# A change to a kernel

A Trainium2 kernel in raw Bass. Each change is traced through the code before it is run; then its result is given, and at the end why.

## The inputs

From the reference program:

~~~python
kernel_name = 'mk_adj_resnorm_d2_adj_r2_86e014'
~~~

The reference program's inputs, by name, type and shape:

~~~text
x: float32 [16, 512, 256]
adj: int32 [16, 512, 512]
L0_gnn_attn_w: float32 [3, 512]
L0_gnn_attn_b: float32 [3]
L0_gnn_W1: float32 [3, 256, 1024]
L0_gnn_b1: float32 [3, 1024]
L0_gnn_W2: float32 [3, 1024, 256]
L0_gnn_b2: float32 [3, 256]
L0_gnn_g1: float32 [3, 256]
L0_gnn_beta1: float32 [3, 256]
L0_gnn_g2: float32 [3, 256]
L0_gnn_beta2: float32 [3, 256]
L1_gnn_W: float32 [256, 256]
L1_gnn_a: float32 [512, 1]
~~~

## The kernel

This version passes the check below.

~~~python
import concourse.bass as bass
from concourse import mybir
from contextlib import ExitStack
B, N, D, F = 16, 512, 256, 1024
FFN_LAYERS = 3
LAST = FFN_LAYERS
LAYERS = FFN_LAYERS + 1
P = 128
NT = N // P
DT = D // P
FT = F // P
EPS = 1e-5
SLOPE = 0.2
MASKED = 9e15
TOP = 16
STREAMS = LAYERS
ORDER = (2, 1, 0, 3)
ROUNDS = B + LAYERS - 1
SLOTS = ROUNDS * LAYERS
HIDDEN = 3
BODY = STREAMS * LAYERS
FIRST_STEP = -3
LOOP_FIRST = (LAYERS - 1) * LAYERS + 1
LOOP_COUNT = (SLOTS - LAYERS * (LAYERS - 1) - 3 - LOOP_FIRST) // BODY
def slot(j):
    if not 0 <= j < SLOTS:
        return None
    layer = ORDER[j % LAYERS]
    b = j // LAYERS - layer
    return (layer, b) if 0 <= b < B else None
def is_ffn(j):
    return slot(j) is not None and slot(j)[0] < FFN_LAYERS
def is_last(j):
    return slot(j) is not None and slot(j)[0] == LAST
def is_skip(j):
    return slot(j) is not None and slot(j)[0] == FFN_LAYERS - 1
def is_first(j):
    return slot(j) is not None and slot(j)[0] == 0
def is_any(j):
    return slot(j) is not None
def before(kind, j):
    return sum(1 for m in range(max(0, min(j, SLOTS))) if kind(m))
def hidden(k, f):
    return (FT * before(is_ffn, k) + f) % HIDDEN
def scores_at(k):
    return (4, 5) if is_last(k + 1) else (6, 7)
class Step:
    def __init__(self, k, turn=None):
        self.k, self.turn = k, turn
    def count(self, kind, j, per, extra=0):
        c = per * before(kind, j) + extra
        if self.turn is None:
            return c
        return self.turn * (per * (before(kind, LOOP_FIRST + BODY) - before(kind, LOOP_FIRST))) + c
    def batch(self, j):
        b = slot(j)[1]
        return b if self.turn is None else self.turn * STREAMS + b
def run_steps(engine, step):
    for k in range(FIRST_STEP, LOOP_FIRST):
        step(Step(k))
    with engine.Fori(0, LOOP_COUNT) as turn:
        for k in range(LOOP_FIRST, LOOP_FIRST + BODY):
            step(Step(k, turn))
    for k in range(LOOP_FIRST + LOOP_COUNT * BODY, SLOTS + 1):
        step(Step(k))
def gnn_kernel(nc, x, adj, attn_w, attn_b, W1, b1, W2, b2, g1, beta1, g2, beta2, W, a, out):
    f32, f32r, bf16, i32 = (mybir.dt.float32, mybir.dt.float32r, mybir.dt.bfloat16, mybir.dt.int32)
    ALU = mybir.AluOpType
    ACT = mybir.ActivationFunctionType
    x_v = x.rearrange("b (t p) d -> b p t d", p=P)
    out_v = out.rearrange("b (t p) d -> b p t d", p=P)
    adj_v = adj.rearrange("b (t p) j -> b p t j", p=P)
    ctx = ExitStack()
    with ctx:
        def sb(name, shape, dt=f32):
            return ctx.enter_context(nc.sbuf_tensor(name, shape, dt))
        def bank(name):
            return ctx.enter_context(nc.psum_tensor(name, [P, 512], f32))
        def sem(name):
            return ctx.enter_context(nc.semaphore(name))
        w1h = sb("w1h", [P, FFN_LAYERS, DT, F], f32r)
        w1l = sb("w1l", [P, FFN_LAYERS, DT, F], f32r)
        w2h = sb("w2h", [P, FFN_LAYERS, FT, D], f32r)
        w2l = sb("w2l", [P, FFN_LAYERS, FT, D], f32r)
        wg = sb("wg", [P, DT, D])
        attn_b_w = sb("attn_b_w", [P, FFN_LAYERS, 2, D])
        a_b = sb("a_b", [P, 2, D])
        b2_b = sb("b2_b", [P, FFN_LAYERS, D])
        g1_b = sb("g1_b", [P, FFN_LAYERS, D])
        beta1_b = sb("beta1_b", [P, FFN_LAYERS, D])
        g2_b = sb("g2_b", [P, FFN_LAYERS, D])
        beta2_b = sb("beta2_b", [P, FFN_LAYERS, D])
        attn_bias = sb("attn_bias", [P, FFN_LAYERS])
        b1_col = sb("b1_col", [P, FFN_LAYERS * FT])
        ident = sb("ident", [P, P])
        minus_half = sb("minus_half", [P, NT])
        waited = sb("waited", [P, NT])
        feat = [sb(f"feat{q}", [P, NT, D]) for q in range(STREAMS)]
        mask = [sb(f"mask{q}", [P, NT, N], bf16) for q in range(STREAMS)]
        wh = sb("wh", [P, NT, D])
        prob = [sb(f"prob{i}", [P, NT, N]) for i in range(2)]
        small = sb("small", [P, N])
        hid = [sb(f"hid{i}", [P, NT, D]) for i in range(2)]
        hTh = sb("hTh", [P, DT, N], f32r)
        hTl = sb("hTl", [P, DT, N], f32r)
        gf = sb("gf", [P, 2, N])
        gh = sb("gh", [P, HIDDEN, N], f32r)
        gl = sb("gl", [P, 2, N], f32r)
        dot = sb("dot", [P, 2, 2, NT])
        source = sb("source", [P, 2, NT])
        carrier = sb("carrier", [P, NT])
        low = sb("low", [P, 2, NT])
        den = sb("den", [P, 2, NT])
        rden = sb("rden", [P, NT])
        top = sb("top", [P, 2, TOP])
        stats = {n: sb(f"stats_{n}", [P, NT, 6]) for n in ("att", "fin", "ffn", "skip")}
        mom = {n: sb(f"mom_{n}", [P, NT, 2]) for n in ("att", "fin", "ffn", "skip")}
        veps = {n: sb(f"veps_{n}", [P, NT]) for n in ("att", "fin", "ffn", "skip")}
        rstd = {n: sb(f"rstd_{n}", [P, NT]) for n in ("att", "fin", "ffn", "skip")}
        tb = [bank(f"tb{i}") for i in range(2)]
        fb = [bank(f"fb{i}") for i in range(2)]
        yb = [bank(f"yb{i}") for i in range(2)]
        ab = [bank(f"ab{i}") for i in range(2)]
        sj = tb[0]
        consts_loaded = sem("consts_loaded")
        ident_ready = sem("ident_ready")
        weights_in = [sem(f"weights_in{i}") for i in range(2)]
        weights_hi = sem("weights_hi")
        weights_lo = sem("weights_lo")
        x_loaded = sem("x_loaded")
        adj_loaded = sem("adj_loaded")
        diag_loaded = sem("diag_loaded")
        skip_added = sem("skip_added")
        stored = sem("stored")
        hT_out = sem("hT_out")
        pT_out = sem("pT_out")
        agg_out = sem("agg_out")
        sj_out = sem("sj_out")
        up_out = sem("up_out")
        down_out = sem("down_out")
        xT_out = sem("xT_out")
        wh_out = sem("wh_out")
        hTh_done = sem("hTh_done")
        pT_copied = sem("pT_copied")
        small_done = sem("small_done")
        relu_done = sem("relu_done")
        exp_done = sem("exp_done")
        gelu_done = sem("gelu_done")
        xT_copied = sem("xT_copied")
        wh_copied = sem("wh_copied")
        elu_exp = sem("elu_exp")
        hTl_done = sem("hTl_done")
        gl_done = sem("gl_done")
        dots_done = sem("dots_done")
        masked_done = sem("masked_done")
        cut_done = sem("cut_done")
        elu_in = sem("elu_in")
        ab_read = sem("ab_read")
        att_var = sem("att_var")
        att_norm = sem("att_norm")
        fin_sum = sem("fin_sum")
        fin_var = sem("fin_var")
        fin_norm = sem("fin_norm")
        ffn_sum = sem("ffn_sum")
        ffn_var = sem("ffn_var")
        ffn_norm = sem("ffn_norm")
        skip_var = sem("skip_var")
        skip_norm = sem("skip_norm")
        mask_made = sem("mask_made")
        diag_made = sem("diag_made")
        score_made = sem("score_made")
        plus_b2 = sem("plus_b2")
        att_rstd = sem("att_rstd")
        fin_rstd = sem("fin_rstd")
        ffn_rstd = sem("ffn_rstd")
        skip_rstd = sem("skip_rstd")
        def stream(j):
            return slot(j)[1] % STREAMS
        chunks = []
        for l in range(FFN_LAYERS):
            for d in range(DT):
                chunks.append((W1[l].rearrange("(d p) n -> p d n", p=P)[:, d, :],
                               w1h[:, l, d, :], w1l[:, l, d, :]))
            for h in range(2):
                rows = slice(h * FT // 2, (h + 1) * FT // 2)
                chunks.append((W2[l].rearrange("(f p) n -> p f n", p=P)[:, rows, :],
                               w2h[:, l, rows, :].rearrange("p f n -> p (f n)"),
                               w2l[:, l, rows, :].rearrange("p f n -> p (f n)")))
        def staged(c):
            return hid[c % 2][:, :, :].rearrange("p t d -> p (t d)")
        def load_views():
            yield wg[:, :, :], W.rearrange("(d p) n -> p d n", p=P)
            yield attn_b_w[:, :, :, :].rearrange("p l s d -> p (l s d)"), attn_w.rearrange("l d -> (l d)")
            yield a_b[:, :, :].rearrange("p s d -> p (s d)"), a.rearrange("d o -> (d o)")
            for dst, src in ((b2_b, b2), (g1_b, g1), (beta1_b, beta1), (g2_b, g2), (beta2_b, beta2)):
                yield dst[:, :, :].rearrange("p l d -> p (l d)"), src.rearrange("l d -> (l d)")
            yield attn_bias[:, :], attn_b
        N_CONSTS = 10
        block = ctx.enter_context(nc.Block())
        @block.sync
        def _(sp):
            for n, (dst, src) in enumerate(load_views()):
                if n:
                    src = src.partition_broadcast(P)
                sp.dma_start(dst, src).then_inc(consts_loaded, 16)
            with nc.allow_non_contiguous_dma(reason="one small load of a bias, turned"):
                sp.dma_start(b1_col[:, :], b1.rearrange("l (f p) -> p (l f)", p=P)).then_inc(consts_loaded, 16)
            for c, (src, hi, lo) in enumerate(chunks):
                if c >= 2:
                    sp.wait_ge(weights_lo, c - 1)
                dst = staged(c)
                if len(src.shape) == 3:
                    dst = dst.rearrange("p (f n) -> p f n", n=D)
                sp.dma_start(dst, src).then_inc(weights_in[c % 2], 16)
            def step(s):
                k = s.k
                j = k + 3
                if is_first(j):
                    if is_last(k):
                        sp.wait_ge(fin_sum, s.count(is_last, k + 1, 1))
                    elif before(is_first, j):
                        sp.wait_ge(dots_done, s.count(is_any, j - 3, 1))
                    sp.dma_start(feat[stream(j)][:, :, :], x_v[s.batch(j)]).then_inc(x_loaded, 16)
                if is_last(k - 1):
                    sp.wait_ge(fin_norm, s.count(is_last, k, 1))
                    sp.dma_start(out_v[s.batch(k - 1)], wh[:, :, :]).then_inc(stored, 16)
            run_steps(sp, step)
            sp.wait_ge(stored, 16 * B)
        @block.gpsimd
        def _(pool):
            g = nc.gpsimd
            g.memset(ident[:, :], 0.0).then_inc(ident_ready, 1)
            g.memset(minus_half[:, :], -0.5).then_inc(ident_ready, 1)
            pool.wait_ge(ident_ready, 2)
            g.affine_select(out=ident[:, :], in_=ident[:, :], compare_op=ALU.not_equal, fill=1.0,
                            base=0, pattern=[[-1, P]], channel_multiplier=1).then_inc(ident_ready, 1)
            pool.wait_ge(ident_ready, 3)
            pool.wait_ge(consts_loaded, 16 * N_CONSTS)
            def power(kind):
                return g.tensor_tensor(rstd[kind][:, :], veps[kind][:, :], minus_half[:, :], ALU.pow)
            def may_wait():
                g.tensor_tensor(waited[:, :], minus_half[:, :], minus_half[:, :], ALU.mult)
                pool.drain()
            def load_adjacency(s, j):
                if is_first(j):
                    if before(is_any, j - 2):
                        pool.wait_ge(masked_done, s.count(is_any, j - 2, NT))
                        may_wait()
                    g.dma_start(mask[stream(j)][:, :, :], adj_v[s.batch(j)]).then_inc(adj_loaded, 16)
                if is_last(j):
                    pool.wait_ge(masked_done, s.count(is_any, j - 6, NT))
                    may_wait()
                    for t in range(NT):
                        cols = slice(t * P, (t + 1) * P)
                        g.dma_start(mask[stream(j)][:, t, cols], adj_v[s.batch(j)][:, t, cols])\
                         .then_inc(diag_loaded, 16)
            def masks(s, j, t):
                if is_first(j):
                    if t == 0:
                        pool.wait_ge(adj_loaded, s.count(is_first, j + 1, 16))
                        may_wait()
                    tile = mask[stream(j)][:, t, :]
                    g.tensor_scalar(tile, tile, 0.0, -MASKED, ALU.is_le, ALU.mult)
                    pool.drain()
                    diag = mask[stream(j)][:, t, t * P:(t + 1) * P]
                    g.affine_select(out=diag, in_=diag, compare_op=ALU.not_equal, fill=0.0, base=0,
                                    pattern=[[-1, P]], channel_multiplier=1).then_inc(mask_made, 1)
                if is_last(j):
                    if t == 0:
                        pool.wait_ge(diag_loaded, s.count(is_last, j + 1, 16 * NT))
                        may_wait()
                    diag = mask[stream(j)][:, t, t * P:(t + 1) * P]
                    g.tensor_scalar(diag, diag, 0.0, -MASKED, ALU.is_le, ALU.mult).then_inc(diag_made, 1)
            def score_sum(s, j, t):
                pool.wait_ge(relu_done, s.count(is_any, j, NT, t + 1))
                p = prob[j % 2][:, t, :]
                g.tensor_tensor(p, p, small[:, :], ALU.add).then_inc(score_made, 1)
            def step(s):
                k = s.k
                if is_ffn(k):
                    l = slot(k)[0]
                    pool.wait_ge(hT_out, s.count(is_ffn, k + 1, DT))
                    h = hid[k % 2][:, :, :]
                    bias = b2_b[:, l:l + 1, :].to_broadcast([P, NT, D])
                    g.tensor_tensor(h, h, bias, ALU.add).then_inc(plus_b2, 1)
                if is_last(k - 1):
                    pool.wait_ge(fin_var, s.count(is_last, k, 1))
                    power("fin").then_inc(fin_rstd, 1)
                if is_skip(k - 2):
                    pool.wait_ge(skip_var, s.count(is_skip, k - 1, 1))
                    power("skip").then_inc(skip_rstd, 1)
                if is_ffn(k - 1):
                    pool.wait_ge(ffn_var, s.count(is_ffn, k, 1))
                    power("ffn").then_inc(ffn_rstd, 1)
                load_adjacency(s, k + 4)
                if is_skip(k - 1):
                    pool.wait_ge(ffn_norm, s.count(is_ffn, k, 1))
                    may_wait()
                    g.dma_start(feat[stream(k - 1)][:, :, :], x_v[s.batch(k - 1)], accum_op=ALU.add)\
                     .then_inc(skip_added, 16)
                masks(s, k + 3, 0)
                masks(s, k + 3, 1)
                if is_ffn(k + 1):
                    pool.wait_ge(att_var, s.count(is_ffn, k + 2, 1))
                    power("att").then_inc(att_rstd, 1)
                masks(s, k + 3, 2)
                masks(s, k + 3, 3)
                if is_any(k + 2):
                    for t in range(NT):
                        score_sum(s, k + 2, t)
            run_steps(pool, step)
        @block.scalar
        def _(act):
            ac = nc.scalar
            for c, (src, hi, lo) in enumerate(chunks):
                act.wait_ge(weights_in[c % 2], 16 * (c // 2 + 1))
                ac.activation(hi, staged(c), ACT.Copy).then_inc(weights_hi, 1)
            act.wait_ge(consts_loaded, 16 * N_CONSTS)
            def exponentials(s, j, t):
                act.wait_ge(masked_done, s.count(is_any, j, NT, t + 1))
                p = prob[j % 2][:, t, :]
                ac.activation(p, p, ACT.Exp, bias=low[:, j % 2, t:t + 1], scale=-1.0,
                              accum_out=den[:, j % 2, t:t + 1]).then_inc(exp_done, 1)
            def copy_pT(s, j, t):
                act.wait_ge(pT_out, s.count(is_any, j, NT, t + 1))
                bank = tb[1] if is_last(j) else tb[t % 2]
                ac.activation(prob[j % 2][:, t, :], bank[:, :], ACT.Copy).then_inc(pT_copied, 1)
            def source_scores(s, j, t):
                if t == 0:
                    act.wait_ge(sj_out, s.count(is_any, j + 1, 1))
                    if before(is_any, j):
                        act.wait_ge(score_made, s.count(is_any, j, NT))
                    ac.activation(small[:, :], sj[:, :], ACT.Copy, scale=SLOPE).then_inc(small_done, 1)
                    act.wait_ge(small_done, s.count(is_any, j + 1, 1))
                ac.activation(prob[j % 2][:, t, :], small[:, :], ACT.Relu, bias=source[:, j % 2, t:t + 1],
                              scale=(1.0 - SLOPE) / SLOPE).then_inc(relu_done, 1)
            def step(s):
                k = s.k
                for f in range(FT):
                    if is_ffn(k):
                        l = slot(k)[0]
                        act.wait_ge(up_out, s.count(is_ffn, k, FT, f + 1))
                        if f >= HIDDEN or before(is_ffn, k):
                            act.wait_ge(down_out, s.count(is_ffn, k, FT, f + 1 - HIDDEN))
                        if f >= 2 or before(is_ffn, k):
                            act.wait_ge(gl_done, s.count(is_ffn, k, FT, f - 1))
                        b, i = b1_col[:, l * FT + f:l * FT + f + 1], hidden(k, f)
                        ac.activation(gh[:, i, :], fb[f % 2][:, :], ACT.Gelu, bias=b)
                        ac.activation(gf[:, f % 2, :], fb[f % 2][:, :], ACT.Gelu, bias=b).then_inc(gelu_done, 1)
                    if is_any(k + 1) and f == 1 and not is_last(k):
                        for t in range(NT):
                            exponentials(s, k + 1, t)
                    if is_ffn(k + 1):
                        if f == 1:
                            copy_pT(s, k + 1, 0)
                            copy_pT(s, k + 1, 1)
                        if f in (2, 3):
                            copy_pT(s, k + 1, f)
                        if f == 6:
                            for d in range(DT):
                                act.wait_ge(hT_out, s.count(is_ffn, k + 1, DT, d + 1))
                                ac.activation(hTh[:, d, :], tb[d][:, :], ACT.Copy).then_inc(hTh_done, 1)
                    if is_last(k) and f == 1:
                        act.wait_ge(elu_in, s.count(is_last, k + 1, 1))
                        ac.activation(wh[:, :, :], wh[:, :, :], ACT.Exp).then_inc(elu_exp, 1)
                    if is_last(k + 1) and f >= 6:
                        copy_pT(s, k + 1, f - 6)
                    if is_any(k + 2) and f in scores_at(k):
                        n = f - scores_at(k)[0]
                        source_scores(s, k + 2, 2 * n)
                        source_scores(s, k + 2, 2 * n + 1)
                if is_last(k + 1):
                    if is_any(k + 2):
                        for t in range(NT):
                            exponentials(s, k + 2, t)
                    copy_pT(s, k + 1, 2)
                    copy_pT(s, k + 1, 3)
                j = k + 3
                if is_last(j):
                    for d in range(DT):
                        act.wait_ge(xT_out, s.count(is_last, j, DT, d + 1))
                        ac.activation(prob[j % 2][:, d, :], tb[d][:, :], ACT.Copy).then_inc(xT_copied, 1)
                    if before(is_last, j):
                        act.wait_ge(stored, s.count(is_last, j, 16))
                    for h in range(2):
                        act.wait_ge(wh_out, s.count(is_last, j, 2, h + 1))
                        rows = wh[:, 2 * h:2 * h + 2, :].rearrange("p t d -> p (t d)")
                        ac.activation(rows, ab[h][:, :], ACT.Copy).then_inc(wh_copied, 1)
            run_steps(act, step)
        @block.vector
        def _(dve):
            v = nc.vector
            for c, (src, hi, lo) in enumerate(chunks):
                dve.wait_ge(weights_hi, c + 1)
                v.tensor_tensor(lo, staged(c), hi.bitcast(f32), ALU.subtract).then_inc(weights_lo, 1)
            dve.wait_ge(consts_loaded, 16 * N_CONSTS)
            def moments(kind, rows, done):
                dve.drain()
                for t in range(NT):
                    v.bn_aggr(mom[kind][:, t, :], stats[kind][:, t, :])
                dve.drain()
                v.tensor_scalar(veps[kind][:, :], mom[kind][:, :, 1], EPS, None, ALU.add).then_inc(done, 1)
            def variance(kind, rows, done):
                dve.drain()
                for t in range(NT):
                    v.bn_stats(stats[kind][:, t, :], rows[:, t, :])
                moments(kind, rows, done)
            def centre(kind, rows, gamma):
                for t in range(NT):
                    v.scalar_tensor_tensor(out=rows[:, t, :], in0=rows[:, t, :], scalar=mom[kind][:, t, 0:1],
                                           in1=gamma, op0=ALU.subtract, op1=ALU.mult)
                dve.drain()
            def scale(kind, rows, dst, beta, done):
                for t in range(NT):
                    last = v.scalar_tensor_tensor(out=dst[:, t, :], in0=rows[:, t, :], scalar=rstd[kind][:, t:t + 1],
                                                  in1=beta, op0=ALU.mult, op1=ALU.add)
                last.then_inc(done, 1)
            def normalise(kind, rows, dst, done):
                for t in range(NT):
                    last = v.tensor_scalar(dst[:, t, :], rows[:, t, :], mom[kind][:, t, 0:1],
                                           rstd[kind][:, t:t + 1], ALU.subtract, ALU.mult)
                last.then_inc(done, 1)
            def cut(s, j, t):
                p, rest = prob[j % 2][:, t, :], ab[1][:, :]
                dve.wait_ge(exp_done, s.count(is_any, j, NT, t + 1))
                v.tensor_copy(carrier[:, t:t + 1], minus_half[:, t:t + 1])
                v.max(top[:, t % 2, 0:8], p)
                dve.drain()
                v.match_replace(rest, top[:, t % 2, 0:8], p, -1.0)
                dve.drain()
                v.max(top[:, t % 2, 8:16], rest)
                dve.drain()
                v.scalar_tensor_tensor(out=p, in0=p, scalar=top[:, t % 2, TOP - 1:TOP], in1=p,
                                       op0=ALU.is_ge, op1=ALU.mult).then_inc(cut_done, 1)
            def masked_scores(s, j, t):
                dve.wait_ge(score_made, s.count(is_any, j, NT, t + 1))
                if t == 0:
                    dve.wait_ge(mask_made, s.count(is_first, j + 1, NT))
                    if before(is_last, j + 1):
                        dve.wait_ge(diag_made, s.count(is_last, j + 1, NT))
                v.tensor_copy(carrier[:, t:t + 1], minus_half[:, t:t + 1])
                p = prob[j % 2][:, t, :]
                v.tensor_tensor_reduce(out=p, in0=p, in1=mask[stream(j)][:, t, :], scale=-1.0, scalar=3e38, op0=ALU.add,
                                       op1=ALU.min, accum_out=low[:, j % 2, t:t + 1]).then_inc(masked_done, 1)
            def dots(s, j, n):
                l = slot(j)[0]
                if l == LAST:
                    rows, vec = wh, a_b[:, n, :]
                    dve.wait_ge(wh_copied, s.count(is_last, j + 1, 2))
                else:
                    rows, vec = feat[stream(j)], attn_b_w[:, l, n, :]
                    if l == 0:
                        dve.wait_ge(x_loaded, s.count(is_first, j + 1, 16))
                for t in range(NT):
                    v.tensor_tensor_reduce(out=prob[j % 2][:, 2 * n + t // 2, t % 2 * D:(t % 2 + 1) * D],
                                           in0=rows[:, t, :], in1=vec, scale=1.0, scalar=0.0, op0=ALU.mult,
                                           op1=ALU.add, accum_out=dot[:, j % 2, n, t:t + 1])
                if n == 1:
                    dve.drain()
                    bias = 0.0 if l == LAST else attn_bias[:, l:l + 1]
                    v.tensor_scalar(source[:, j % 2, :], dot[:, j % 2, 0, :], bias, 1.0 - SLOPE,
                                    ALU.add, ALU.mult).then_inc(dots_done, 1)
            def attended(s, j, h):
                q, rows = stream(j), hid[j % 2]
                if h == 0:
                    dve.drain()
                    dve.wait_ge(exp_done, s.count(is_any, j + 1, NT))
                    v.reciprocal(rden[:, :], den[:, j % 2, :])
                    dve.drain()
                dve.wait_ge(agg_out, s.count(is_any, j, NT, 2 * h + 2))
                for t in (2 * h, 2 * h + 1):
                    got = ab[h][:, (t % 2) * D:(t % 2 + 1) * D]
                    if is_last(j):
                        last = v.tensor_scalar(rows[:, t, :], got, rden[:, t:t + 1], None, ALU.mult)
                    else:
                        last = v.scalar_tensor_tensor(out=rows[:, t, :], in0=got, scalar=rden[:, t:t + 1],
                                                      in1=feat[q][:, t, :], op0=ALU.mult, op1=ALU.add)
                last.then_inc(ab_read, 1)
                if not is_last(j):
                    dve.drain()
                    for t in (2 * h, 2 * h + 1):
                        v.bn_stats(stats["att"][:, t, :], rows[:, t, :])
            def step(s):
                k = s.k
                for f in range(FT):
                    if is_ffn(k):
                        dve.wait_ge(gelu_done, s.count(is_ffn, k, FT, f + 1))
                        if f >= 2 or before(is_ffn, k):
                            dve.wait_ge(down_out, s.count(is_ffn, k, FT, f - 1))
                        high = gh[:, hidden(k, f), :].bitcast(f32)
                        v.tensor_tensor(gl[:, f % 2, :], gf[:, f % 2, :], high, ALU.subtract)\
                         .then_inc(gl_done, 1)
                    if is_any(k + 1) and f < 2 and not is_last(k):
                        masked_scores(s, k + 1, 2 * f)
                        masked_scores(s, k + 1, 2 * f + 1)
                    if f == 0:
                        if is_ffn(k - 1):
                            h = hid[(k - 1) % 2]
                            dve.wait_ge(down_out, s.count(is_ffn, k, FT))
                            dve.wait_ge(plus_b2, s.count(is_ffn, k, 1))
                            for i in range(2):
                                rows = h[:, 2 * i:2 * i + 2, :].rearrange("p t d -> p (t d)")
                                v.tensor_tensor(rows, yb[i][:, :], rows, ALU.add).then_inc(ffn_sum, 1)
                        if is_last(k):
                            attended(s, k, 0)
                            attended(s, k, 1)
                            dve.drain()
                            v.tensor_scalar(wh[:, :, :], hid[k % 2][:, :, :], 0.0, None, ALU.min).then_inc(elu_in, 1)
                    if f == 1:
                        if is_ffn(k - 1):
                            variance("ffn", hid[(k - 1) % 2], ffn_var)
                        if is_last(k - 1):
                            dve.wait_ge(fin_rstd, s.count(is_last, k, 1))
                            normalise("fin", hid[(k - 1) % 2], wh, fin_norm)
                    if f == 2 and is_ffn(k - 1):
                        l, h = slot(k - 1)[0], hid[(k - 1) % 2]
                        centre("ffn", h, g2_b[:, l, :])
                        dve.wait_ge(ffn_rstd, s.count(is_ffn, k, 1))
                        scale("ffn", h, feat[stream(k - 1)], beta2_b[:, l, :], ffn_norm)
                        dve.drain()
                    if is_ffn(k + 1):
                        l, h = slot(k + 1)[0], hid[(k + 1) % 2]
                        if f == 3:
                            attended(s, k + 1, 0)
                        if f == 4:
                            attended(s, k + 1, 1)
                            moments("att", h, att_var)
                            centre("att", h, g1_b[:, l, :])
                        if f == 5:
                            dve.wait_ge(att_rstd, s.count(is_ffn, k + 2, 1))
                            scale("att", h, h, beta1_b[:, l, :], att_norm)
                        if f == 6:
                            for d in range(DT):
                                dve.wait_ge(hTh_done, s.count(is_ffn, k + 1, DT, d + 1))
                                v.tensor_tensor(hTl[:, d, :], tb[d][:, :], hTh[:, d, :].bitcast(f32), ALU.subtract)\
                                 .then_inc(hTl_done, 1)
                    if is_any(k + 2) and f in ((2, 3) if is_last(k + 1) else (3, 5)):
                        dots(s, k + 2, f // 3 if is_last(k + 1) else (f - 3) // 2)
                    if is_last(k + 1):
                        if 4 <= f:
                            cut(s, k + 1, f - 4)
                        if f in (6, 7) and is_any(k + 2):
                            masked_scores(s, k + 2, 2 * (f - 6))
                            masked_scores(s, k + 2, 2 * (f - 6) + 1)
                    if f == 6 and is_skip(k - 1):
                        q = stream(k - 1)
                        dve.wait_ge(skip_added, s.count(is_skip, k, 16))
                        v.tensor_copy(carrier[:, :], minus_half[:, :])
                        variance("skip", feat[q], skip_var)
                    if f == 5 and is_last(k):
                        h = hid[k % 2]
                        dve.wait_ge(elu_exp, s.count(is_last, k + 1, 1))
                        v.scalar_tensor_tensor(out=wh[:, :, :], in0=wh[:, :, :], scalar=-1.0,
                                               in1=feat[stream(k)][:, :, :], op0=ALU.add, op1=ALU.add)
                        dve.drain()
                        v.scalar_tensor_tensor(out=h[:, :, :], in0=h[:, :, :], scalar=0.0, in1=wh[:, :, :],
                                               op0=ALU.max, op1=ALU.add).then_inc(fin_sum, 1)
                    if f == 6 and is_last(k):
                        variance("fin", hid[k % 2], fin_var)
                    if f == 7 and is_skip(k - 3):
                        q = stream(k - 3)
                        dve.wait_ge(skip_rstd, s.count(is_skip, k - 2, 1))
                        normalise("skip", feat[q], feat[q], skip_norm)
            run_steps(dve, step)
        @block.tensor
        def _(pe):
            te = nc.tensor
            pe.wait_ge(ident_ready, 3)
            pe.wait_ge(consts_loaded, 16 * N_CONSTS)
            pe.wait_ge(weights_lo, len(chunks))
            def transpose4(dst, tiles):
                for n, tile in enumerate(tiles):
                    last = te.transpose(dst[:, n * P:(n + 1) * P], tile, ident[:, :])
                return last
            def targets(s, j):
                pe.wait_ge(dots_done, s.count(is_any, j + 1, 1))
                if is_ffn(j - 1):
                    pe.wait_ge(hTh_done, s.count(is_ffn, j - 1, DT, 1))
                    pe.wait_ge(hTl_done, s.count(is_ffn, j - 1, DT, 1))
                transpose4(sj, [dot[:, j % 2, 1, t:t + 1].to_broadcast([P, P]) for t in range(NT)])\
                    .then_inc(sj_out, 1)
            def turn(s, j, t):
                if is_last(j):
                    pe.wait_ge(cut_done, s.count(is_last, j, NT, t + 1))
                    if t:
                        pe.wait_ge(pT_copied, s.count(is_any, j, NT, t))
                else:
                    pe.wait_ge(exp_done, s.count(is_any, j, NT, t + 1))
                    if t >= 2:
                        pe.wait_ge(pT_copied, s.count(is_any, j, NT, t - 1))
                b = 1 if is_last(j) else t % 2
                transpose4(tb[b], [prob[j % 2][:, t, i * P:(i + 1) * P] for i in range(NT)]).then_inc(pT_out, 1)
            def aggregate(s, j, t):
                x_rows = wh if is_last(j) else feat[stream(j)]
                if t % 2 == 0:
                    if before(is_any, j):
                        pe.wait_ge(ab_read, s.count(is_any, j, 2))
                    if before(is_last, j + 2):
                        pe.wait_ge(wh_copied, s.count(is_last, j + 2, 2))
                pe.wait_ge(pT_copied, s.count(is_any, j, NT, t + 1))
                for i in range(NT):
                    last = te.matmul(ab[t // 2][:, (t % 2) * D:(t % 2 + 1) * D],
                                     prob[j % 2][:, t, i * P:(i + 1) * P], x_rows[:, i, :],
                                     start=(i == 0), stop=(i == NT - 1))
                last.then_inc(agg_out, 1)
            def up(s, k, f):
                l = slot(k)[0]
                if f >= 2 or before(is_ffn, k):
                    pe.wait_ge(gelu_done, s.count(is_ffn, k, FT, f - 1))
                cols = slice(f * P, (f + 1) * P)
                for n, (w, h) in enumerate([(w1h, hTh), (w1l, hTh), (w1h, hTl)]):
                    for d in range(DT):
                        if f == 0 and n != 1:
                            pe.wait_ge((hTh_done, None, hTl_done)[n], s.count(is_ffn, k, DT, d + 1))
                        last = te.matmul(fb[f % 2][:, :], w[:, l, d, cols], h[:, d, :],
                                         start=(n == 0 and d == 0), stop=(n == 2 and d == DT - 1))
                last.then_inc(up_out, 1)
            def down(s, k, f):
                l = slot(k)[0]
                pe.wait_ge(gl_done, s.count(is_ffn, k, FT, f + 1))
                for t in range(NT):
                    if f == 0 and t % 2 == 0 and before(is_ffn, k):
                        pe.wait_ge(ffn_sum, s.count(is_ffn, k, 2, t // 2 - 1))
                    rows = yb[t // 2][:, (t % 2) * D:(t % 2 + 1) * D]
                    for n, (g, w) in enumerate([(gh, w2h), (gh, w2l), (gl, w2h)]):
                        i = hidden(k, f) if g is gh else f % 2
                        last = te.matmul(rows, g[:, i, t * P:(t + 1) * P], w[:, l, f, :],
                                         start=(f == 0 and n == 0 and t % 2 == 0),
                                         stop=(f == FT - 1 and n == 2), skip_group_check=True)
                last.then_inc(down_out, 1)
            def features(s, j):
                q = stream(j)
                pe.wait_ge(skip_norm, s.count(is_skip, j - 3, 1))
                pe.wait_ge(small_done, s.count(is_any, j, 1))
                pe.wait_ge(ab_read, s.count(is_any, j - 1, 2))
                for d in range(DT):
                    transpose4(tb[d], [feat[q][:, t, d * P:(d + 1) * P] for t in range(NT)]).then_inc(xT_out, 1)
                for d in range(DT):
                    pe.wait_ge(xT_copied, s.count(is_last, j, DT, d + 1))
                for t in range(NT):
                    for d in range(DT):
                        last = te.matmul(ab[t // 2][:, (t % 2) * D:(t % 2 + 1) * D],
                                         prob[j % 2][:, d, t * P:(t + 1) * P], wg[:, d, :],
                                         start=(d == 0), stop=(d == DT - 1))
                    if t % 2:
                        last.then_inc(wh_out, 1)
            def step(s):
                k = s.k
                for f in range(FT):
                    if is_ffn(k + 1) and f in (2, 3):
                        turn(s, k + 1, f)
                    if is_ffn(k):
                        if f + 2 < FT:
                            up(s, k, f + 2)
                        down(s, k, f)
                    if is_ffn(k + 1):
                        if f == 1:
                            turn(s, k + 1, 0)
                            turn(s, k + 1, 1)
                        if 1 <= f <= 3:
                            aggregate(s, k + 1, f - 1)
                        if f == 3:
                            aggregate(s, k + 1, 3)
                        if f == 5:
                            pe.wait_ge(att_norm, s.count(is_ffn, k + 2, 1))
                            h = hid[(k + 1) % 2]
                            for d in range(DT):
                                transpose4(tb[d], [h[:, t, d * P:(d + 1) * P] for t in range(NT)]).then_inc(hT_out, 1)
                        if f == 6:
                            up(s, k + 1, 0)
                        if f == 7:
                            up(s, k + 1, 1)
                    if is_last(k + 1):
                        if f >= 5:
                            turn(s, k + 1, f - 5)
                        if f >= 6:
                            aggregate(s, k + 1, f - 6)
                    if f == scores_at(k)[0] and is_any(k + 2):
                        targets(s, k + 2)
                if is_last(k + 1):
                    turn(s, k + 1, 3)
                    aggregate(s, k + 1, 2)
                    aggregate(s, k + 1, 3)
                if is_last(k + 3):
                    features(s, k + 3)
            run_steps(pe, step)
_INS = ["x", "adj", "L0_gnn_attn_w", "L0_gnn_attn_b", "L0_gnn_W1", "L0_gnn_b1", "L0_gnn_W2", "L0_gnn_b2",
        "L0_gnn_g1", "L0_gnn_beta1", "L0_gnn_g2", "L0_gnn_beta2", "L1_gnn_W", "L1_gnn_a"]
_OUT = (B, N, D)
def kernel(**inputs):
    import numpy as np
    import concourse.bacc as bacc
    from concourse import mybir as mb
    from concourse.bass_utils import run_bass_kernel_spmd
    nc = bacc.Bacc("TRN2", target_bir_lowering=False, num_devices=1)
    arrays, args = {}, []
    for name in _INS:
        v = np.ascontiguousarray(inputs[name])
        arrays[f"in_{name}"] = v
        args.append(nc.dram_tensor(f"in_{name}", v.shape, mb.dt.from_np(v.dtype), kind="ExternalInput").ap())
    args.append(nc.dram_tensor("out_0", _OUT, mb.dt.float32, kind="ExternalOutput").ap())
    gnn_kernel(nc, *args)
    r = run_bass_kernel_spmd(nc, [arrays], core_ids=[0])
    return r.results[0]["out_0"]
~~~

## The check

Each version is built for the chip and then run in the instruction-level simulator with its race detector on. The run must end, and the outputs must be finite and agree with the reference within bounds. A version can fail by a data race, a semaphore race, a deadlock, NaN or inf, wrong values, a read of memory that it has not written, or a refusal by the build. The simulator fills memory that was never written with NaN and refuses most reads of bytes that still belong to an earlier tile.

## Change 1, to the kernel above

~~~diff
--- before.py
+++ after.py
@@ -43,7 +43,7 @@
 def hidden(k, f):
     return (FT * before(is_ffn, k) + f) % HIDDEN
 def scores_at(k):
-    return (4, 5) if is_last(k + 1) else (6, 7)
+    return 4 if is_last(k + 1) else 6
 class Step:
     def __init__(self, k, turn=None):
         self.k, self.turn = k, turn
@@ -298,13 +298,11 @@
                     may_wait()
                     g.dma_start(feat[stream(k - 1)][:, :, :], x_v[s.batch(k - 1)], accum_op=ALU.add)\
                      .then_inc(skip_added, 16)
-                masks(s, k + 3, 0)
-                masks(s, k + 3, 1)
+                for t in range(NT):
+                    masks(s, k + 2, t)
                 if is_ffn(k + 1):
                     pool.wait_ge(att_var, s.count(is_ffn, k + 2, 1))
                     power("att").then_inc(att_rstd, 1)
-                masks(s, k + 3, 2)
-                masks(s, k + 3, 3)
                 if is_any(k + 2):
                     for t in range(NT):
                         score_sum(s, k + 2, t)
@@ -350,6 +348,14 @@
                     if is_any(k + 1) and f == 1 and not is_last(k):
                         for t in range(NT):
                             exponentials(s, k + 1, t)
+                    j = k + 2
+                    if f == 1 and is_last(j):
+                        if before(is_last, j):
+                            act.wait_ge(stored, s.count(is_last, j, 16))
+                        for h in range(2):
+                            act.wait_ge(wh_out, s.count(is_last, j, 2, h + 1))
+                            rows = wh[:, 2 * h:2 * h + 2, :].rearrange("p t d -> p (t d)")
+                            ac.activation(rows, ab[h][:, :], ACT.Copy).then_inc(wh_copied, 1)
                     if is_ffn(k + 1):
                         if f == 1:
                             copy_pT(s, k + 1, 0)
@@ -365,10 +371,17 @@
                         ac.activation(wh[:, :, :], wh[:, :, :], ACT.Exp).then_inc(elu_exp, 1)
                     if is_last(k + 1) and f >= 6:
                         copy_pT(s, k + 1, f - 6)
-                    if is_any(k + 2) and f in scores_at(k):
-                        n = f - scores_at(k)[0]
-                        source_scores(s, k + 2, 2 * n)
-                        source_scores(s, k + 2, 2 * n + 1)
+                    if is_last(k + 1):
+                        if is_any(k + 2) and f in (4, 5):
+                            source_scores(s, k + 2, 2 * f - 8)
+                            source_scores(s, k + 2, 2 * f - 7)
+                    else:
+                        if is_any(k + 2) and f == 7:
+                            source_scores(s, k + 2, 0)
+                            source_scores(s, k + 2, 1)
+                    if f == 0 and is_any(k + 1) and not is_last(k):
+                        source_scores(s, k + 1, 2)
+                        source_scores(s, k + 1, 3)
                 if is_last(k + 1):
                     if is_any(k + 2):
                         for t in range(NT):
@@ -380,12 +393,6 @@
                     for d in range(DT):
                         act.wait_ge(xT_out, s.count(is_last, j, DT, d + 1))
                         ac.activation(prob[j % 2][:, d, :], tb[d][:, :], ACT.Copy).then_inc(xT_copied, 1)
-                    if before(is_last, j):
-                        act.wait_ge(stored, s.count(is_last, j, 16))
-                    for h in range(2):
-                        act.wait_ge(wh_out, s.count(is_last, j, 2, h + 1))
-                        rows = wh[:, 2 * h:2 * h + 2, :].rearrange("p t d -> p (t d)")
-                        ac.activation(rows, ab[h][:, :], ACT.Copy).then_inc(wh_copied, 1)
             run_steps(act, step)
         @block.vector
         def _(dve):
@@ -490,9 +497,9 @@
                         high = gh[:, hidden(k, f), :].bitcast(f32)
                         v.tensor_tensor(gl[:, f % 2, :], gf[:, f % 2, :], high, ALU.subtract)\
                          .then_inc(gl_done, 1)
-                    if is_any(k + 1) and f < 2 and not is_last(k):
-                        masked_scores(s, k + 1, 2 * f)
-                        masked_scores(s, k + 1, 2 * f + 1)
+                    if is_any(k + 1) and f == 1 and not is_last(k):
+                        for t in range(NT):
+                            masked_scores(s, k + 1, t)
                     if f == 0:
                         if is_ffn(k - 1):
                             h = hid[(k - 1) % 2]
@@ -537,17 +544,19 @@
                     if is_any(k + 2) and f in ((2, 3) if is_last(k + 1) else (3, 5)):
                         dots(s, k + 2, f // 3 if is_last(k + 1) else (f - 3) // 2)
                     if is_last(k + 1):
-                        if 4 <= f:
-                            cut(s, k + 1, f - 4)
+                        if 3 <= f < 6:
+                            cut(s, k + 1, f - 3)
                         if f in (6, 7) and is_any(k + 2):
                             masked_scores(s, k + 2, 2 * (f - 6))
                             masked_scores(s, k + 2, 2 * (f - 6) + 1)
+                        if f == 7:
+                            cut(s, k + 1, 3)
                     if f == 6 and is_skip(k - 1):
                         q = stream(k - 1)
                         dve.wait_ge(skip_added, s.count(is_skip, k, 16))
                         v.tensor_copy(carrier[:, :], minus_half[:, :])
                         variance("skip", feat[q], skip_var)
-                    if f == 5 and is_last(k):
+                    if f == 6 and is_last(k):
                         h = hid[k % 2]
                         dve.wait_ge(elu_exp, s.count(is_last, k + 1, 1))
                         v.scalar_tensor_tensor(out=wh[:, :, :], in0=wh[:, :, :], scalar=-1.0,
@@ -555,7 +564,7 @@
                         dve.drain()
                         v.scalar_tensor_tensor(out=h[:, :, :], in0=h[:, :, :], scalar=0.0, in1=wh[:, :, :],
                                                op0=ALU.max, op1=ALU.add).then_inc(fin_sum, 1)
-                    if f == 6 and is_last(k):
+                    if f == 7 and is_last(k):
                         variance("fin", hid[k % 2], fin_var)
                     if f == 7 and is_skip(k - 3):
                         q = stream(k - 3)
@@ -628,13 +637,14 @@
                                          start=(f == 0 and n == 0 and t % 2 == 0),
                                          stop=(f == FT - 1 and n == 2), skip_group_check=True)
                 last.then_inc(down_out, 1)
-            def features(s, j):
+            def turn_features(s, j):
                 q = stream(j)
                 pe.wait_ge(skip_norm, s.count(is_skip, j - 3, 1))
                 pe.wait_ge(small_done, s.count(is_any, j, 1))
-                pe.wait_ge(ab_read, s.count(is_any, j - 1, 2))
                 for d in range(DT):
                     transpose4(tb[d], [feat[q][:, t, d * P:(d + 1) * P] for t in range(NT)]).then_inc(xT_out, 1)
+            def features(s, j):
+                pe.wait_ge(ab_read, s.count(is_any, j - 1, 2))
                 for d in range(DT):
                     pe.wait_ge(xT_copied, s.count(is_last, j, DT, d + 1))
                 for t in range(NT):
@@ -653,6 +663,8 @@
                         if f + 2 < FT:
                             up(s, k, f + 2)
                         down(s, k, f)
+                    if f == 0 and is_last(k + 2):
+                        features(s, k + 2)
                     if is_ffn(k + 1):
                         if f == 1:
                             turn(s, k + 1, 0)
@@ -675,14 +687,14 @@
                             turn(s, k + 1, f - 5)
                         if f >= 6:
                             aggregate(s, k + 1, f - 6)
-                    if f == scores_at(k)[0] and is_any(k + 2):
+                    if f == scores_at(k) and is_any(k + 2):
                         targets(s, k + 2)
                 if is_last(k + 1):
                     turn(s, k + 1, 3)
                     aggregate(s, k + 1, 2)
                     aggregate(s, k + 1, 3)
                 if is_last(k + 3):
-                    features(s, k + 3)
+                    turn_features(s, k + 3)
             run_steps(pe, step)
 _INS = ["x", "adj", "L0_gnn_attn_w", "L0_gnn_attn_b", "L0_gnn_W1", "L0_gnn_b1", "L0_gnn_W2", "L0_gnn_b2",
         "L0_gnn_g1", "L0_gnn_beta1", "L0_gnn_g2", "L0_gnn_beta2", "L1_gnn_W", "L1_gnn_a"]
~~~

### Trace

1. Hunks in order.
- `scores_at` returns one integer, 4 or 6; PE's comparison and the ACT branches follow it.
- Pool: all four `masks` tiles move from slot k+3 to k+2 (`mask`, `mask_made`, `diag_made`).
- ACT: the `ab` to `wh` copies, with the `stored` and `wh_out` waits, move from the end of step j-3 to f==1 of step j-2.
- ACT: `source_scores` tiles 0,1 run at f==7, and tiles 2,3 at f==0 of the next step (`small`, `prob`, `relu_done`). When slot k+1 is last, f 4,5 remain.
- DVE: the `masked_scores` of f 0,1 all move to f==1; cuts at f 3,4,5 and 7; ELU at f==6; "fin" variance at f==7.
- PE: `features` splits into `turn_features` (end of step j-3, `tb`) and `features` (f==0 of step j-2, `ab`).

2. Slot kinds: j%4 = 0,1,2,3 gives layers 2,1,0,3. Layer 3 has b = j//4 - 3, so the first last slot is 15. SLOTS = 76, LOOP_FIRST = 13, LOOP_COUNT = 48//16 = 3, so the body is k = 13..28, run with turn 0,1,2.

3. Pool masks. Could a score sum or masked score need a mask made too late? At step k, `masks(s, k + 2, t)` precedes `score_sum(s, k + 2, t)`, and its adjacency DMA was issued at step k-2. `masked_scores` waits for `mask_made` at `s.count(is_first, j + 1, NT)`, an exact count. The DVE progress needed before these masks is `masked_done` before slot k+2 and the `fin_var`, `skip_var`, `ffn_var` and `ffn_norm` counts that Pool waits for, made at DVE step k f==2 or earlier. No cycle forms.

4. Split source scores. Tiles 2,3 of slot k+1 run at ACT step k f==0, after gelu(k,0). That gelu needs `up_out`, issued by PE in step k-1, and earlier `down_out`/`gl_done`. Pool's `score_sum` for them is at the end of its step k-1, and DVE wants `score_made` at step k f==1. Between them DVE does only gl and `ffn_sum`; `plus_b2` for slot k-1 came from Pool step k-1, before the score sums. `small` is rewritten only after `act.wait_ge(score_made, s.count(is_any, j, NT))`. The conditions pair: both halves require that slot k is not last and k+1 exists. It holds.

5. `tb[0]` as `sj`. The next turn into it waits for `exp_done`, which follows masked scores, sums, relu and `small_done`. With slot k+1 last, `targets` waits for `dots_done`, which DVE produces after the preceding masked scores. `turn_features` waits for `small_done` itself. `tb[1]` was released by up(k+1,0), which waits for both `hTh_done` and `hTl_done`. Closed.

6. `turn_features` lost its `ab_read` wait. Does the xT copy overwrite `prob[j % 2]` while aggregate(j-2) reads it? ACT waits for `xT_out`, from a transpose queued behind those matmuls; the Trainium skill's TensorE page says matmuls start and complete in program order, and a transpose is a matmul. The `ab` writes keep the wait inside `features`.

7. `features` at PE step k f==0, k%4==1: `xT_copied` comes from ACT's end of step k-1, and `ab_read` covers slots through k, attended in DVE step k-1. Next comes aggregate(k+1) at f==1, whose `pe.wait_ge(wh_copied, s.count(is_last, j + 2, 2))` counts slot k+2. So banks `ab` are handed PE, ACT, PE in order. up(k,3) needs gelu(k,1), which ACT issues before its wh copy; no deadlock.

8. Now the moved copy's other guard, the one that frees `wh`:
`if before(is_last, j): act.wait_ge(stored, s.count(is_last, j, 16))`, with j = k+2.
Who reads `wh` then? SP: `sp.dma_start(out_v[s.batch(k - 1)], wh[:, :, :]).then_inc(stored, 16)`. The `before` test is Python, evaluated once per emitted body step with the static k, not with turn.
- Previously j = k+3: slot 15 was handled at k = 12, in the prologue, where omitting the wait is right. The body's cases were k = 16,20,24,28 (j = 19,23,27,31), all with before >= 1.
- Now slot 15 is handled at k = 13 = LOOP_FIRST, inside the `Fori`. before(is_last, 15) examines slots 3, 7, 11, with b = -3, -2, -1: none valid, so 0. No wait is emitted for that body step.

9. Run the trips. Turn 0, k = 13: j = 15, no earlier store, harmless. k = 17: j = 19 waits for stored 16; k = 21 waits for 32; k = 25, j = 27, waits for 48, covering slots 15, 19, 23. At k = 28, SP issues the store of slot 27. Turn 1, k = 13, stands for step 29 and j = 31: it should wait for 64, but has no `stored` wait. ACT writes both halves of `wh` while nothing shows that the store of slot 27 has finished reading it. Turn 2 repeats this with slot 43's store and slot 47's copy.

10. Could another path order them? `stored` is waited on only in this ACT line and at the very end of SP. `fin_norm` orders DVE's write before the store begins, not the store's read before ACT. SP's later x loads share its queue, but the Trainium skill's DMA page makes the completion semaphore the author's ordering and says completion is not FIFO per issuing engine; moreover the x load for slot 30 is issued at SP step 27, before the store. `wh_out` concerns PE's matmuls, which touch `ab`, not `wh`. `exp_done`/`masked_done` concern `prob`. The read and write stay unordered.

11. Is another guard lost the same way at k = 13? `before(is_last, j + 2)` in aggregate for j = 14 counts slots below 16, giving 1, so it is emitted. `before(is_any, j)` in source_scores is nonzero. Of these, only the `stored` guard is affected.

12. Remaining DVE moves. Cuts at f 3..5 write `ab[1]` after attended(k) in the previous step; cut 3 at f==7 coincides with aggregates into `ab[0]` only, since aggregate 2 follows turn 3, which waits for `cut_done` 4. ACT's f==6,7 copies need turns 0 and 1, hence cuts 0 and 1. masked_scores before cut 3 needs relu from f 4,5. ELU at f==6 still waits for `elu_exp`; variance at f==7 drains first; Pool reads `fin_var` in the next step. These hold.

13. Weighing: no deadlock, illegal operand or count mismatch turned up elsewhere. The missing wait is fixed in the emitted body and certain in turns 1 and 2. Timing probably leaves the values intact, since the store was issued about a step earlier, but the accesses have no ordering edge. The forecast is a data race on `wh` between SP's output store and ACT's copy.

Verdict before the run: it fails with a data race (chance of passing: 6 in 100).

### Result

The version failed with a data race.

~~~text
RaceCondition: Single-core race (core 0)
WRITE(carrier) without proper synchronization with prior op WRITE(carrier) which is DVE instruction #808, but this WRITE is only synchronized with DVE instructions through #795.
Prior Instruction I-4820 : DVE TensorCopy wait:S[score_made]>=R[DVE_tmp_4817] out=[dt.float32@carrier_set+3:[[4, 128], [1, 1]]] in=[dt.float32@minus_half_set+3:[[4, 128], [1, 1]]] 
Current Instruction I-4823 : DVE TensorCopy wait:S[exp_done]>=R[DVE_tmp_4705] out=[dt.float32@carrier_set+3:[[4, 128], [1, 1]]] in=[dt.float32@minus_half_set+3:[[4, 128], [1, 1]]] 
~~~

## Trying a fix

The message reports two DVE writes of `carrier` column 3. I-4820, waiting on `score_made`, is the copy in `masked_scores(s, k + 2, 3)`; I-4823, waiting on `exp_done`, is the one in `cut(s, k + 1, 3)`. Change 1 put that cut after the masked scores at f==7, so its drains no longer separate the writes. Its `exp_done` count covers slot k+1 only, hence ordering through #795, not #808. A drain between the two supplies the edge and keeps the new order. The other cuts are separated by drains or by their own slot's `exp_done`. Separately, steps 8 to 10 found the missing `stored` wait: at k = 13 its static guard is false in every turn. Waiting always gives 64 times turn there, which is zero in turn 0.

~~~diff
--- before.py
+++ after.py
@@ -351,6 +351,5 @@
                     j = k + 2
                     if f == 1 and is_last(j):
-                        if before(is_last, j):
-                            act.wait_ge(stored, s.count(is_last, j, 16))
+                        act.wait_ge(stored, s.count(is_last, j, 16))
                         for h in range(2):
                             act.wait_ge(wh_out, s.count(is_last, j, 2, h + 1))
@@ -551,4 +550,5 @@
                             masked_scores(s, k + 2, 2 * (f - 6) + 1)
                         if f == 7:
+                            dve.drain()
                             cut(s, k + 1, 3)
                     if f == 6 and is_skip(k - 1):
~~~

The drain completes the copy for slot k+2 before cut 3 writes the same column. The unconditional `stored` wait asks for 0, 64 and 128 at k = 13, exactly the stores already due, and SP issues each of them without needing this ACT copy, so no cycle forms. The drain adds no cross-engine wait. The main risk is another race later in the run that the early stop hid; the moved features and mask work show none on recount, so passing is likely. Chance of passing: 84 in 100.

The patched version passed the check.

The run confirms that both hunks together pass the check; the patched version was not run on a chip. The drain cures the reported fault by ordering the two `carrier` writes. It also makes cut 3 wait for tile 3's `tensor_tensor_reduce`. One reading above is wrong: the `exp_done` wait does not explain #795. That wait reaches back only to DVE work of about f==1, and the fifteen instructions of cuts 0 to 2, drains left out, lie between that point and #808. #795 is at most thirteen before #808, so that ordering comes from something other than the `exp_done` wait. Putting cut 3 back before the masked scores would serve too, but undoes that line. The `stored` hunk was not tested alone, so its need is not proven by a run.

## Why change 1 failed

The rule comes from the message: the checker does not take DVE issue order as ordering two overlapping writes. A drain or a wait that covers the earlier write has to stand between them. In the passing kernel cut 3 ran first, and its three `dve.drain()` calls came after its own `carrier` copy and before tile 3's masked copy.

On a chip this pair does no harm by the code: both write -0.5 from `minus_half`, and nothing reads `carrier`. Only the checker objects to it.

The trace in hindsight. The forecast was right, but by a wrong cause: steps 8 to 10 and 13 blame `wh`, while the message names `carrier`. Step 12 is false: "These hold". It weighed the moved cut 3 for `ab[1]`, turns and relu, never for the `carrier` column it shares with `masked_scores` tile 3, with no drain between. Step 13's "a data race on `wh`" names the wrong pair.

The lost `stored` wait recounts correctly: before(is_last, 15) = 0 at k = 13, yet turn 1 needs 64. It is a fault in the printed code, first met at step 29; no run shows it. The patched version waits there in every turn. No step rested on left-out lines.

To carry over. When calls on one Vector queue are reordered, list every buffer each call writes, dummy targets included, and check at least that a drain or a covering wait stands between overlapping writes, and between a write and a later read of it, in the new order. When work moves to a later step, as the `wh` copy moved from step j-3 to step j-2, re-evaluate its Python-time guards at the first step of the loop body.
